# A change to a kernel

A Trainium2 kernel in raw Bass. Each change is traced through the code before it is run; then its result is given, and at the end why.

## The inputs

The reference program's inputs, by name, type and shape:

~~~text
x: float32 [32, 256, 128]
adj: float32 [32, 256, 256]
L0_gnn_w_se: float32 [3, 128]
L0_gnn_b_se: float32 [3]
L0_gnn_conv1_w: float32 [128, 128, 1]
L0_gnn_bn1_g: float32 [128]
L0_gnn_bn1_b: float32 [128]
L0_gnn_bn1_m: float32 [128]
L0_gnn_bn1_v: float32 [128]
L0_gnn_conv2_w: float32 [128, 128, 17]
L0_gnn_bn2_g: float32 [128]
L0_gnn_bn2_b: float32 [128]
L0_gnn_bn2_m: float32 [128]
L0_gnn_bn2_v: float32 [128]
L0_gnn_w_msg: float32 [128, 128]
L0_gnn_b_msg: float32 [128]
L0_gnn_w_ih: float32 [384, 256]
L0_gnn_b_ih: float32 [384]
L0_gnn_w_hh: float32 [384, 128]
L0_gnn_b_hh: float32 [384]
~~~

## The kernel

This version passes the check below. Parts that the changes do not touch are left out, as marked.

~~~python
from contextlib import ExitStack
import numpy as np
import concourse.bass as bass
from concourse import mybir
ALU = mybir.AluOpType
ACT = mybir.ActivationFunctionType
F32 = mybir.dt.float32
F32R = mybir.dt.float32r
P = 128
B = 32
N = 256
TAPS = 17
PAD = 8
# ... lines 14 to 16 left out
C = GB * N
PH = 4
NI = N // PH
J = (N + 2 * PAD) // PH
JP = PAD // PH
CH = 512
NC = C // CH
MB = N // P
NB = CH // P
TG = TAPS // 4
SL = GB * J
QS = SL // NC
RUN = QS - 4 * JP
KIND = 16
Q = GB // 4
MW = P + 4
D2, D3, H3, F0, F1, F2, F3, E1, E3 = range(9)
NS = 9
S01, S02, S13, S23, S0123 = range(4, 9)
NSUM = 5
PRODUCTS = [
    (H3, S0123, True), (D2, S02, True), (D3, S13, False),
    (E1, S01, True), (F0, 0, True), (F1, 1, False),
    (E3, S23, False), (F2, 2, False), (F3, 3, False),
]
NP = len(PRODUCTS)
G1, G2, B1, B2, M1, M2, V1, V2, BIR, BIZ, BHR, BHZ, BHN, BIN = range(14)
KNM = 14
NPAR = 15
ISD1, ISD2, SC1, SC2, SH1, SH2, TM1, TM2, BR, BZ, BH, NSC2 = range(12)
NVEC = 12
# ... lines 48 to 54 stand in the diff
        def sb(name, shape, dt=F32):
            return ctx.enter_context(nc.sbuf_tensor(name, shape, dt))
        def sem(name):
            return ctx.enter_context(nc.semaphore(name))
        x = sb("x", [P, C])
        xr = sb("xr", [P, 4, CH])
        xs, r = xr[:, 0:2, :], xr[:, 2:4, :]
        x_hi, x_lo = sb("x_hi", [P, C], F32R), sb("x_lo", [P, C], F32R)
        xn = sb("xn", [P, C // P, P])
        adj = sb("adj", [P, 2, 2, MB, N])
        H = sb("H", [P, PH, SL])
        EF = sb("EF", [P, 2, 10, QS])
        V_hi, V_lo = sb("V_hi", [P, NS, SL], F32R), sb("V_lo", [P, NS, SL], F32R)
        cw_hi = sb("cw_hi", [P, TAPS + NSUM * TG, P], F32R)
        cw_lo = sb("cw_lo", [P, TAPS + NSUM * TG, P], F32R)
        w_hl = sb("w_hl", [P, 2, NW, P], F32R)
        w_hi, w_lo = w_hl[:, 0], w_hl[:, 1]
        first = sb("first", [P, P + MW + NPAR])
        w_first, wm, cst = first[:, 0:P], first[:, P:P + MW], first[:, P + MW:]
        idn = sb("idn", [P, P])
        vec = sb("vec", [P, NVEC])
        bias_rows = sb("bias_rows", [P, MW])
        S = sb("S", [P, Q, MB, 4, 4])
# ... lines 78 to 83 left out
        ones_r, bmsg_r = m_hi[:, 0:P], m_hi[:, P:P + MW]
        z, hn = sb("z", [P, 2, CH]), sb("hn", [P, 2, CH])
# ... lines 86 to 93 left out
        P1_later = ef[:, 2 * CH:4 * CH].rearrange("p (c n) -> p c n", c=2)
        S_later = [hn[:, 0, :]] + [ef[:, (j % 2) * CH:(j % 2 + 1) * CH] for j in (1, 2)]
        S_first = [x[:, CH:2 * CH], xr[:, 0], xr[:, 1]]
# ... lines 97 to 100 left out
        tapsum = [x[:, i * CH:(i + 1) * CH].rearrange("p (g o) -> p g o", g=TG) for i in range(4)]
        tapsum.append(hn[:, 0, :].rearrange("p (g o) -> p g o", g=TG))
        last_tap = z[:, 1, 0:P].rearrange("p (g o) -> p g o", g=1)
        bmsg = z[0:2, 1, P:P + MW]
        w_hhr = z[:, 1, CH - P:CH]
        bank = [ctx.enter_context(nc.psum_tensor(f"bank{i}", [P, CH], F32)) for i in range(8)]
        conv1_bank = bank[0]
        msg_bank = [bank[1], bank[7]]
        lr_bank = [bank[6], bank[1]]
        turn_bank = [bank[6], bank[6], bank[6], bank[0]]
        turn_final_bank = [bank[0], bank[1]]
        r_bank, z_bank, in_bank, hn_bank = bank[2], bank[3], bank[4], bank[5]
        dist_bank = bank[2:6]
        nmp_bank = [bank[1], bank[0]]
# ... lines 115 to 121 stand in the diff
        adj_loaded = [sem(f"adj_loaded{s}") for s in range(2)]
        out_stored = [sem(f"out_stored{k}") for k in range(NC)]
        bias_loaded, taps_loaded = sem("bias_loaded"), sem("taps_loaded")
        first_loaded, gatesw_loaded = sem("first_loaded"), sem("gatesw_loaded")
        warm_ready = sem("warm_ready")
        pconst_ready, eps_added, pool_step = sem("pconst_ready"), sem("eps_added"), sem("pool_step")
        vec_ready, setup_step = sem("vec_ready"), sem("setup_step")
        whi_ready, small_ready, gatesw_ready = sem("whi_ready"), sem("small_ready"), sem("gatesw_ready")
        tapsum_ready, cwhi_ready, cw_ready = sem("tapsum_ready"), sem("cwhi_ready"), sem("cw_ready")
        xhi_ready, x_ready = sem("xhi_ready"), sem("x_ready")
        conv1_done, h_ready = sem("conv1_done"), sem("h_ready")
        rows_step, rows_ready = sem("rows_step"), sem("rows_ready")
        lr_done, lr_ready = sem("lr_done"), sem("lr_ready")
        msg_done, msg_ready = sem("msg_done"), sem("msg_ready")
# ... lines 136 to 142 left out
        bias_spread, bias_kept, bias_set = sem("bias_spread"), sem("bias_kept"), sem("bias_set")
# ... lines 144 to 156 left out
        def chunk(t, k):
            return t[:, k * CH:(k + 1) * CH]
        def nodes(t, b, mb):
            return t[:, b * N + mb * P:b * N + (mb + 1) * P]
        def both_blocks(bank):
            return bank[:, 0:MB * MW].rearrange("p (m c) -> p m c", m=MB)
        def part(t, s, k):
            return t[:, s, k * QS:(k + 1) * QS]
        def phase(t, c):
            return t[:, :].rearrange("p (k c m) -> p c k m", k=NC, c=PH)[:, c]
        def inner(c):
            return H[:, c, :].rearrange("p (k m) -> p k m", k=NC)[:, :, 2 * JP:2 * JP + RUN]
# ... lines 169 to 175 left out
        def _(sp):
            def load_x(g, k):
                sp.dma_start(chunk(x, k), xt_d[g, :, k * CH:(k + 1) * CH]).then_inc(x_loaded[k], 16)
            def load_xs(g, k):
                sp.dma_start(xs[:, k % 2], xt_d[g, :, k * CH:(k + 1) * CH]).then_inc(xs_loaded[k % 2], 16)
            def load_xn(g, k):
                sp.dma_start(xn[:, NB * k:NB * k + NB, :],
                             xn_d[g, :, NB * k:NB * k + NB, :]).then_inc(xn_loaded[k], 16)
            def load_adj(g, pair):
                sp.dma_start(adj[:, pair % 2], adj_d[g, pair]).then_inc(adj_loaded[pair % 2], 16)
            def store(g, k):
                sp.wait_ge(out_ready, 4 * g + k + 1)
                sp.dma_start(out_d[g, :, NB * k:NB * k + NB, :],
                             xn[:, NB * k:NB * k + NB, :]).then_inc(out_stored[k], 16)
            def store_last(g):
                def rows(a, b):
                    return out_d[g, :, a:b, :], xn[:, a:b, :]
                sp.wait_ge(out_ready, 4 * g + 1)
                sp.dma_start(*rows(0, NB)).then_inc(out_stored[0], 16)
                for k in (1, 2):
                    sp.wait_ge(act_out_ready, k)
                    sp.dma_start(*rows(NB * k, NB * k + NB)).then_inc(out_stored[k], 16)
                k = NC - 1
                sp.wait_ge(out_ready, 4 * g + 2)
                sp.dma_start(*rows(NB * k, NB * k + 2)).then_inc(out_stored[k], 16)
                sp.wait_ge(act_out_ready, 3)
                sp.dma_start(*rows(NB * k + 2, NB * k + NB)).then_inc(out_stored[k], 16)
            def load_adj_late(g, pair):
# ... lines 204 to 212 stand in the diff
            sp.dma_start(idn[:, :], idn_d[:, :]).then_inc(idn_loaded, 16)
            sp.dma_start(w_hhr, wsm_d[:, 0:P]).then_inc(hhr_loaded, 16)
            load_adj(0, 0)
            load_adj(0, 1)
            sp.wait_ge(cw_ready, 4)
            load_x(0, 0)
            load_x(0, 2)
            sp.wait_ge(prod_used, 2)
            load_x(0, 1)
            load_adj_late(0, 2)
            sp.wait_ge(cw_ready, 7)
            load_x(0, 3)
            sp.wait_ge(slot_diff, 4)
            sp.dma_start(w_rest, wsm_d[:, P:]).then_inc(gatesw_loaded, 16)
            load_adj_late(0, 3)
            sp.wait_ge(cw_ready, NP)
            for k in range(NC):
                load_xn(0, k)
            for s in range(2):
                sp.wait_ge(prod_used, 4 + 2 * s)
                load_xs(1, s)
            def group(g, more):
                for s in range(2):
                    sp.wait_ge(a_ready, 8 * g + 2 * s + 6)
                    load_adj(g + 1, s)
                for k in range(NC):
                    sp.wait_ge(diff_ready, 4 * g + k + 1)
                    load_x(g + 1, k)
                    if k < 2:
                        sp.wait_ge(msg_done, 8 * g + 2 * k + 10)
                        load_xs(g + 1, k + 2)
                if more:
                    for s in range(2):
                        sp.wait_ge(msg_done, 8 * g + 2 * s + 14)
                        load_xs(g + 2, s)
# ... lines 248 to 251 left out
                for k in range(NC):
                    sp.wait_ge(out_stored[k], 16 * g + 16)
                    load_xn(g + 1, k)
            with sp.Fori(0, NG - 2) as g:
                group(g, True)
            group(NG - 2, False)
            store_last(NG - 1)
            for k in range(NC):
                sp.wait_ge(out_stored[k], 16 * NG + (16 if k == NC - 1 else 0))
        @block.tensor
        def _(pe):
            def mm(out, lhs, rhs, start=False, stop=False):
                return nc.tensor.matmul(out, lhs, rhs, start=start, stop=stop, skip_group_check=True)
            def three(out, w_h, w_l, v_h, v_l, start, stop):
# ... lines 266 to 277 stand in the diff
                return mm(bank[:, 0:cols].rearrange("p (m c) -> p m c", c=MW), ones_r[:, :], rows, start=start)
# ... lines 279 to 289 stand in the diff
                    spread(bank, MB * MW, True)
                for mb in range(MB):
                    own = src.rearrange("p (n b) -> p b n", b=2)[:, b % 2, mb * P:(mb + 1) * P]
                    last = mm(out[:, mb], own, wm[:, :], stop=(mb == MB - 1))
# ... lines 294 to 302 stand in the diff
                        last = nc.tensor.transpose(out[:, i * N + mb * P:i * N + (mb + 1) * P],
                                                   f32(U[:, i, mb]).rearrange("p b k -> p (b k)"), idn[:, :])
                last.then_inc(lr_done, 1)
            def distances(g, q, first=False):
                pe.wait_ge(lr_ready, 2 * g + q + 1)
                if q == 1:
# ... lines 309 to 314 stand in the diff
                        last = mm(dist_bank[i][:, mb * N:(mb + 1) * N], LR[rows, 0, mb * P:(mb + 1) * P],
                                  LR[rows, 1, :], start=True, stop=True)
                        if mb == MB - 1:
                            last.then_inc(dist_done, 1)
            def gather(g, b, first):
                pair = b // 2
# ... lines 321 to 328 stand in the diff
                    else:
                        pe.wait_ge(y_ready, 4 * g)
                elif b % 2 == 0:
                    pe.wait_ge(m_ready, 4 * g + pair - 1)
                for mb in range(MB):
                    last = mm(nmp_bank[pair % 2][:, :].rearrange("p (n b) -> p b n", b=2)[:, b % 2], msg[:, b, mb, :],
                              A[b % 4][:, mb * N:(mb + 1) * N], start=(b % 2 == 0 and mb == 0), stop=(mb == MB - 1))
                last.then_inc(nmp_done, 1)
            def conv2(g, n, first):
                slot, f, extra = PRODUCTS[n]
                if n == 0:
                    pe.wait_ge(h3_ready, 4 * g + 4)
                elif n == 1:
                    pe.wait_ge(va_ready, 4 * g + 4)
                if first and n >= 3:
                    pe.wait_ge(slot_lo, n - 2)
                elif n == 3:
# ... lines 346 to 349 left out
                    pe.wait_ge(y_ready, 4 * g - 1)
                if n == 1 and not first:
                    pe.wait_ge(msg_ready, 8 * g + 8)
                if n >= 2:
                    if (n - 2) % 3 == 0:
                        pe.wait_ge(s_ready, 3 * g + (n - 2) // 3 + 1)
                    else:
                        pe.wait_ge(prod_used, 6 * g + (n - 2) - (n - 2) // 3)
                for t in range(TG + extra):
                    w = 4 * t if t == TG else (4 * t + f if f < 4 else TAPS + TG * (f - 4) + t)
                    vh, vl = (V[:, slot, :].rearrange("p (k m) -> p k m", k=NC)[:, :, 2 * t:2 * t + RUN]
                              for V in (V_hi, V_lo))
                    last = three(conv2_bank[n % 2][:, :], cw_hi[:, w, :], cw_lo[:, w, :], vh, vl, t == 0,
                                 t == TG + extra - 1)
# ... lines 364 to 370 stand in the diff
                    pe.wait_ge(idn_loaded, 16)
                    turn_rows(0, 0, True)
                elif n == 2:
                    distances(0, 0, True)
                elif n == 3:
                    turn_rows(0, 1, True)
                    gather(0, 0, True)
                elif n == 4:
                    distances(0, 1)
                    gather(0, 1, True)
                elif n == 5:
                    gather(0, 2, True)
                    gather(0, 3, True)
                elif n == 6:
                    gather(0, 4, True)
                elif n == 7:
# ... lines 387 to 390 left out
            def mix_stage(g, first):
                for n in range(NP):
                    conv2(g, n, first)
                    if first:
                        first_between(n)
                    elif n == 0:
                        turn(g - 1, NC - 1, False)
                        pe.wait_ge(z_ready, 4 * g)
                        pe.wait_ge(hn_ready, 4 * g)
                        pe.wait_ge(narg_ready, 4 * g)
                        distances(g, 0)
                        pe.wait_ge(msg_ready, 8 * g + 7)
                        turn_rows(g, 1)
                    if n == 3 and not first:
                        distances(g, 1)
                    if n >= 1 and not first:
                        gather(g, n - 1, first)
            def gates(g, k, last):
# ... lines 409 to 414 stand in the diff
                if k >= 1:
                    pe.wait_ge(hn_ready, 4 * g + k)
                part(hn_bank, HHN, xk, start=True, stop=True)
                if k >= 1:
                    pe.wait_ge(z_ready, 4 * g + k)
                part(z_bank, HHZ, xk, start=True).then_inc(gx_done, 1)
                if k == NC - 1 and not last:
                    pe.wait_ge(y_ready, 4 * g + 2)
                    turn_rows(g + 1, 0)
                if k == 0:
                    pe.wait_ge(m_ready, 4 * g + 1)
                part(r_bank, IMR, mk)
                if k >= 1:
                    part(r_bank, ICR, ck, stop=True).then_inc(rhn_done, 1)
                if k == NC - 1 and not last:
                    conv1(g + 1, k)
# ... lines 431 to 436 left out
                if k < NC - 1 and not last:
                    conv1(g + 1, k)
# ... lines 439 to 443 left out
            def turn(g, k, last):
# ... lines 445 to 447 left out
                elif k in (1, 2):
                    pe.wait_ge(y_ready, 4 * g + k)
                elif k == NC - 1 and not last:
# ... lines 451 to 455 left out
            def gates_final(g):
                k = NC - 1
                xk, mk, ck = ((chunk(a, k), chunk(b, k)) for a, b in ((x_hi, x_lo), (m_hi, m_lo), (c_hi, c_lo)))
                def part(out, w, v, start=False, stop=False):
                    return three(out[:, :], w_hi[:, w, :], w_lo[:, w, :], v[0], v[1], start, stop)
# ... lines 461 to 482 left out
            def gru_stage(g, last):
                for k in range(NC):
                    if last and k == NC - 1:
                        gates_final(g)
                        turn_final(g)
                    else:
                        gates(g, k, last)
                        if k >= 1:
                            turn(g, k - 1, last)
                    if not last:
                        messages(g + 1, 2 * k)
                        messages(g + 1, 2 * k + 1)
            def warm(n):
                for _ in range(n):
# ... lines 497 to 508 stand in the diff
            with pe.Fori(0, NG - 1) as g:
                gru_stage(g, False)
                mix_stage(g + 1, False)
            gru_stage(NG - 1, True)
        @block.scalar
        def _(act):
            def v(c):
# ... lines 516 to 523 stand in the diff
                    act.wait_ge(gx_done, 4 * g + k - 3)
                nc.scalar.activation(chunk(x_hi, k), src, ACT.Copy).then_inc(xhi_ready, 1)
            def relu1(g, k, first=False):
                act.wait_ge(conv1_done, 4 * g + k + 1)
                src = (conv1_first_bank[k] if first else conv1_bank)[:, :].rearrange("p (c m) -> p c m", c=PH)
                dst = H[:, :, k * QS + 2 * JP:k * QS + 2 * JP + RUN]
# ... lines 530 to 536 stand in the diff
                if b < 2:
                    act.wait_ge(*((m_ready, 4 * g - 1), (prod_used, 6 * g - 1))[b])
                else:
                    act.wait_ge(msg_ready, 8 * g + b - 1)
                rows = bias_rows[:, :].rearrange("p (o d) -> p o d", o=1).broadcast_to([P, MB, MW])
# ... lines 542 to 548 stand in the diff
                    act.wait_ge(dist_done, 8 * g + 4)
                src = (lr_first_bank if first else lr_bank)[q]
                nc.scalar.activation(LR[:, :, :], src[:, :].rearrange("p (i n) -> p i n", i=2),
                                     ACT.Copy).then_inc(lr_ready, 1)
            def weights(g, b):
                act.wait_ge(dist_done, 8 * g + b + 1)
                if b >= 4:
                    act.wait_ge(nmp_done, 8 * g + b - 3)
                nc.scalar.activation(A[b % 4], dist_bank[b % 4][:, :], ACT.Exp).then_inc(exp_ready, 1)
            def sums_hi(g, pair):
                act.wait_ge(nmp_done, 8 * g + 2 * pair + 2)
                nc.scalar.activation(chunk(m_hi, pair), nmp_bank[pair % 2][:, :], ACT.Copy).then_inc(mhi_ready, 1)
            def h3_hi(g, k):
                act.wait_ge(h_ready, 4 * g + k + 1)
                nc.scalar.activation(part(V_hi, H3, k), part(H, 3, k), ACT.Copy).then_inc(h3hi_ready, 1)
            def d_hi(g, k):
                act.wait_ge(d_ready, 4 * g + k + 1)
                nc.scalar.activation(V_hi[:, D2:D3 + 1, k * QS:(k + 1) * QS], EF[:, k % 2, 8:10, :],
                                     ACT.Copy).then_inc(vahi_ready, 1)
            def slot_high(slot, src, done, n):
                act.wait_ge(done, n)
                nc.scalar.activation(V_hi[:, slot, :], src, ACT.Copy).then_inc(slot_hi, 1)
            def late_hi(g, k):
                act.wait_ge(ef_ready, 4 * g + k - 3)
                nc.scalar.activation(V_hi[:, F0:F3 + 1, k * QS:(k + 1) * QS], EF[:, k % 2, 4:8, :], ACT.Copy)
                nc.scalar.activation(V_hi[:, E1:E3 + 1, k * QS:(k + 1) * QS], odd_e(k), ACT.Copy).then_inc(vbhi_ready, 1)
            def shared(g, j, first):
# ... lines 576 to 580 left out
                src, dst = conv2_bank[(3 * j) % 2][:, :], (S_first if first else S_later)[j]
                nc.scalar.activation(dst, src, ACT.Identity,
# ... lines 583 to 586 left out
            def mix_stage(g, first):
                if first:
# ... lines 589 to 594 left out
                    act.wait_ge(hhr_ready, 1)
                    weights(g, 0)
                    weights(g, 1)
                    slot_high(F1, F_one, slot_diff, 2)
                    weights(g, 2)
                    weights(g, 3)
                    sum_hi(3)
                    slot_high(E3, E_all[:, 3], ehigh_ready, 1)
                    shared(g, 1, first)
                    operands(g, 1, True)
                    tap_hi(2)
                    slot_high(F2, F_one, slot_diff, 3)
                    tap_hi(3)
                    weights(g, 4)
# ... lines 609 to 614 stand in the diff
                    weights(g, 0)
                    weights(g, 1)
                    late_hi(g, 3)
                    shared(g, 0, first)
                    operands(g, 1)
                    weights(g, 2)
                    weights(g, 3)
                    sums_hi(g, 0)
                    shared(g, 1, first)
                    weights(g, 4)
                    sums_hi(g, 1)
                    weights(g, 5)
                relu2(g, 0)
                weights(g, 6)
# ... lines 629 to 634 stand in the diff
                relu2(g, 2)
                sums_hi(g, 3)
                relu2(g, 3)
            def normalise(g, k, js=range(NB)):
                act.wait_ge(shift_ready, k)
                for j in js:
                    n = NB * k + j
                    last = nc.scalar.activation(xn[:, n, :], xn[:, n, :], ACT.Identity, bias=shift[:, k, j:j + 1],
                                                scale=rstd[:, n:n + 1])
                last.then_inc(act_out_ready, 1)
            def gru_stage(g, last):
                for k in range(NC):
                    final = last and k == NC - 1
                    if not last:
                        split_x(g + 1, k, False)
# ... lines 650 to 660 left out
                    if not last:
                        relu1(g + 1, k)
                        h3_hi(g + 1, k)
# ... lines 664 to 668 left out
                    nc.scalar.activation(hn[:, k % 2, :], hn[:, k % 2, :], ACT.Tanh,
                                         bias=cst[:, BIN:BIN + 1]).then_inc(n_ready, 1)
                    if not last:
                        message(g + 1, 2 * k)
                        d_hi(g + 1, k)
                        if k < NC - 1:
                            set_bias(g + 1, 2 * k + 2)
                        message(g + 1, 2 * k + 1)
                    if final:
                        act.wait_ge(z_done, 4 * g + k + 1)
                        for h in range(2):
                            half = slice(h * N, (h + 1) * N)
                            nc.scalar.activation(z[:, k % 2, half], z_bank[:, half], ACT.Tanh, bias=v(BZ),
                                                 scale=0.5).then_inc(z_ready, 1)
# ... lines 683 to 692 stand in the diff
            def tap_hi(f):
                dst, src = (t[:, 0:TAPS - 1, :].rearrange("p (g k) o -> p g k o", k=4)[:, :, f] for t in (cw_hi, taps))
                nc.scalar.activation(dst, src, ACT.Copy).then_inc(cwhi_ready, 1)
            def gates_hi():
# ... lines 697 to 712 stand in the diff
            sum_hi(1)
            d_hi(0, 0)
            d_hi(0, 1)
            message(0, 2, True)
            message(0, 3, True)
            sum_hi(0)
            d_hi(0, 2)
            d_hi(0, 3)
            act.wait_ge(tapsum_ready, 3)
            sum_hi(2)
            act.wait_ge(hhr_loaded, 16)
            nc.scalar.activation(w_hi[:, 1, :], w_hhr, ACT.Copy).then_inc(whi_ready, 1)
            for b in range(4, 8):
                message(0, b, True)
# ... lines 727 to 734 left out
        def _(pool):
            def rsqrt(dst, src, eps, n):
                shape = [P, dst.shape[1]]
                nc.gpsimd.tensor_tensor(dst, src, eps.broadcast_to(shape), ALU.add).then_inc(eps_added, 1)
# ... lines 739 to 743 left out
            def step(dst, a, b, op):
                nc.gpsimd.tensor_tensor(dst, a, b, op).then_inc(pool_step, 1)
                steps[0] += 1
                pool.wait_ge(pool_step, steps[0])
# ... lines 748 to 750 left out
            pool.wait_ge(first_loaded, 16)
            rsqrt(pair(vec, ISD1), pair(cst, V1), pconst[:, 0:1], 1).then_inc(eps_added, 1)
            pool.wait_ge(eps_added, 2)
            step(pair(vec, SC1), pair(vec, ISD1), pair(cst, G1), ALU.mult)
            step(pair(vec, TM1), pair(vec, SC1), pair(cst, M1), ALU.mult)
# ... lines 756 to 758 left out
            step(pair(vec, TM1), pair(cst, BIR), pair(cst, BHR), ALU.add)
            step(pair(vec, BR), pair(vec, TM1), half_c.broadcast_to([P, 2]), ALU.mult)
# ... lines 761 to 771 left out
        def _(dve):
            steps = [0]
            def step(ins):
                steps[0] += 1
                ins.then_inc(setup_step, 1)
                dve.wait_ge(setup_step, steps[0])
            def v(c):
                return vec[:, c:c + 1]
            def con(c, n=P):
                return cst[0:n, c:c + 1]
            TT, TS, STT = nc.vector.tensor_tensor, nc.vector.tensor_scalar, nc.vector.scalar_tensor_tensor
            def setup_small():
                rows = H[:, :, :].rearrange("p c (k m) -> p (c k) m", k=NC)
                nc.vector.memset(f32(ones_r[:, :]), 0.0).then_inc(warm_ready, 1)
# ... lines 786 to 792 stand in the diff
                step(nc.vector.memset(f32(U[:, 1, :, :, SQH:SQL + 1]), 1.0))
                dve.wait_ge(whi_ready, 1)
                TT(w_lo[:, 0, :], w_first, f32(w_hi[:, 0, :]), ALU.subtract).then_inc(small_ready, 1)
            def setup_messages():
                dve.wait_ge(bias_loaded, 16)
                step(nc.vector.tensor_copy(bmsg_r[0:2, :], bmsg))
                dve.wait_ge(first_loaded, 16)
                STT(bmsg_r[0:2, :], f32(bmsg_r[0:2, :]), con(KNM, 2), bmsg, ALU.mult,
                    ALU.add).then_inc(small_ready, 1)
            def setup_bias():
                dve.wait_ge(vec_ready, 1)
                step(TS(v(NSC2), v(SC2), -1.0, None, ALU.mult))
            def setup_sum(i, a, b):
                t = taps[:, :, :].rearrange("p (g k) o -> p g k o", k=4)
                return TT(tapsum[i], t[:, :, a, :], t[:, :, b, :], ALU.add)
            def setup_hhr_lo():
                dve.wait_ge(whi_ready, 2)
                TT(w_lo[:, 1, :], w_hhr, f32(w_hi[:, 1, :]), ALU.subtract).then_inc(hhr_ready, 1)
            def setup_gates_lo():
                dve.wait_ge(whi_ready, 3)
                TT(w_lo[:, NF:, :], w_rest.rearrange("p (a b) -> p a b", b=P), f32(w_hi[:, NF:, :]),
                   ALU.subtract).then_inc(gatesw_ready, 1)
            lo_sums, hi_sums = (c[:, TAPS:, :].rearrange("p (s g) o -> p s g o", g=TG) for c in (cw_lo, cw_hi))
            def setup_sum_lo(s, n):
                dve.wait_ge(cwhi_ready, n)
                return TT(lo_sums[:, s], tapsum[s], f32(hi_sums[:, s]), ALU.subtract)
            def setup_last_tap_lo(n):
                dve.wait_ge(cwhi_ready, n)
                return TT(cw_lo[:, TAPS - 1:TAPS, :], last_tap, f32(cw_hi[:, TAPS - 1:TAPS, :]),
                          ALU.subtract)
            def setup_tap_lo(f, n):
                dve.wait_ge(cwhi_ready, n)
                dst, src, hi = (t[:, 0:TAPS - 1, :].rearrange("p (g k) o -> p g k o", k=4)[:, :, f]
# ... lines 826 to 834 stand in the diff
                at = a * SL + q * QS + 2
                return flat[:, at:at + n * SL].rearrange("p (a b) -> p a b", a=n)[:, :, 0:QS]
            def early_differences(g, k):
                dve.wait_ge(h_ready, 4 * g + k + 1)
                TT(EF[:, k % 2, 8, :], part(H, 2, k), part(H, 3, k), ALU.subtract)
                TT(EF[:, k % 2, 9, :], part(H, 3, k), shifted(0, 1, k)[:, 0], ALU.subtract).then_inc(d_ready, 1)
            def h3_lo(g, k):
                dve.wait_ge(h3hi_ready, 4 * g + k + 1)
                TT(part(V_lo, H3, k), part(H, 3, k), f32(part(V_hi, H3, k)), ALU.subtract).then_inc(h3_ready, 1)
            def d_lo(g, k):
                cols = slice(k * QS, (k + 1) * QS)
                dve.wait_ge(vahi_ready, 4 * g + k + 1)
                TT(V_lo[:, D2:D3 + 1, cols], EF[:, k % 2, 8:10, :], f32(V_hi[:, D2:D3 + 1, cols]),
                   ALU.subtract).then_inc(va_ready, 1)
# ... lines 849 to 861 left out
            def slot_low(slot, src, n):
                dve.wait_ge(slot_hi, n)
                TT(V_lo[:, slot, :], src, f32(V_hi[:, slot, :]), ALU.subtract).then_inc(slot_lo, 1)
            def late_differences_e(g, k):
                cols = slice(k * QS, (k + 1) * QS)
                TT(EF[:, k % 2, 0:2, :], H[:, 0:2, cols], H[:, 2:4, cols], ALU.subtract)
                TT(EF[:, k % 2, 2:4, :], H[:, 2:4, cols], shifted(0, 2, k), ALU.subtract).then_inc(e_ready, 1)
            def late_differences_f(g, k):
                dve.wait_ge(e_ready, 4 * g + k - 3)
                first_e = EF[:, k % 2, :, :].rearrange("p a b -> p (a b)")[:, 2:QS + 2]
                TT(EF[:, k % 2, 7, :], EF[:, k % 2, 3, :], first_e, ALU.subtract)
                TT(EF[:, k % 2, 4:7, :], EF[:, k % 2, 0:3, :], EF[:, k % 2, 1:4, :], ALU.subtract).then_inc(ef_ready, 1)
            def late_lo(g, k):
                cols = slice(k * QS, (k + 1) * QS)
# ... lines 876 to 879 left out
            def rows(g, q, first=False):
                dve.wait_ge(msg_ready, 8 * g + 4 * q + 4)
# ... lines 882 to 910 left out
            def sums_lo(g, pair):
                dve.wait_ge(mhi_ready, 4 * g + pair + 1)
                TT(chunk(m_lo, pair), nmp_bank[pair % 2][:, :], f32(chunk(m_hi, pair)),
                   ALU.subtract).then_inc(m_ready, 1)
            def product(g, j, side, first):
# ... lines 916 to 922 left out
                src, shr = conv2_bank[n % 2][:, :], (S_first if first else S_later)[j]
                STT(dst, grid(src), v(NSC2 if side else SC2), grid(shr), ALU.mult, ALU.add).then_inc(prod_used, 1)
# ... lines 925 to 965 left out
            def final_chunk(g):
# ... lines 967 to 978 left out
                TT(rk, chunk(x, k), hk, ALU.subtract).then_inc(diff_ready, 1)
# ... lines 980 to 986 left out
                for h in range(2):
                    rows = xn[:, NB * k + 2 * h:NB * k + 2 * h + 2, :]
# ... lines 989 to 991 left out
                    src = turn_final_bank[h][:, h * N:(h + 1) * N].rearrange("p (a d) -> p a d", a=2)
                    STT(rows, rows, 4.0, src, ALU.mult, ALU.add).then_inc(y_ready, 1)
# ... lines 994 to 1003 left out
            def mix_stage(g, prev):
# ... lines 1005 to 1013 left out
                if not first:
                    rows(g, 1)
                if first:
                    rows(g, 0, first)
# ... lines 1018 to 1022 left out
                    rows(g, 1, first)
# ... lines 1024 to 1055 left out
                    stats_done(1)
                    mask(g, 3)
                    norm_mean(0)
                    norm_mean(1)
                    norm_stats(prev, 2)
                    norm_stats(prev, 3)
                    stats_done(3)
                    sums_lo(g, 0)
                    norm_mean(2)
                    norm_mean(3)
                    normalise(prev, 0)
                    normalise(prev, 1)
                product(g, 1, 0, first)
                mask(g, 4)
                for k in range(NC):
# ... lines 1071 to 1076 stand in the diff
                if first:
                    slot_low(F3, F_one, 6)
                    setup_tap_lo(3, 10).then_inc(cw_ready, 1)
                conv_sum(g, 1, first)
# ... lines 1081 to 1086 stand in the diff
                mask(g, 7)
# ... lines 1088 to 1096 stand in the diff
                for k in range(NC):
                    if last and k == NC - 1:
                        final_chunk(g)
                        continue
                    rk, zk, hk = r[:, k % 2, :], z[:, k % 2, :], hn[:, k % 2, :]
                    if last and k == 2:
                        normalise(g, 0)
                    if not last and k == 0:
                        split_x(g + 1, 0, False)
                    if not last and k == 2:
                        rows(g + 1, 0)
                    dve.wait_ge(r_ready, 4 * g + k + 1)
                    dve.wait_ge(hn_ready, 4 * g + k + 1)
                    STT(hk, rk, 1.0, hk, ALU.add, ALU.mult).then_inc(gated_ready, 1)
                    if not last and k in (1, 2):
                        late_lo(g + 1, k - 1)
                    if not last and k == NC - 1:
                        early_differences(g + 1, k)
                        h3_lo(g + 1, k)
# ... lines 1116 to 1120 left out
                    if not last and k < NC - 1:
                        early_differences(g + 1, k)
                        h3_lo(g + 1, k)
                    dve.wait_ge(n_ready, 4 * g + k + 1)
                    TT(rk, chunk(x, k), hk, ALU.subtract).then_inc(diff_ready, 1)
                    if not last and k < 2:
                        late_differences_e(g + 1, k)
                    dve.wait_ge(diff_ready, 4 * g + k + 1)
                    dve.wait_ge(z_ready, 4 * g + k + 1)
                    STT(rk, zk, -1.0, rk, ALU.add, ALU.mult).then_inc(f_ready, 1)
                    if last and k >= 1:
                        norm_stats(g, k - 1)
                        dve.wait_ge(stats_ready, 4 * g + k)
                        norm_mean(k - 1)
                    if not last:
                        if k < 2:
                            late_differences_f(g + 1, k)
                        if k < NC - 1:
# ... lines 1139 to 1161 stand in the diff
            setup_sum_lo(1, 3).then_inc(cw_ready, 1)
            for k in (0, 1):
                d_lo(0, k)
            for k in (2, 3):
                dve.wait_ge(va_ready, k - 1)
                early_differences(0, k)
            setup_sum(2, 1, 3).then_inc(tapsum_ready, 1)
            for k in (2, 3):
                d_lo(0, k)
            setup_sum_lo(2, 5).then_inc(cw_ready, 1)
            dve.wait_ge(va_ready, NC)
            slots_e_low()
            mix_stage(0, None)
            with dve.Fori(0, NG - 1) as g:
# ... lines 1176 to 1218 left out
~~~

## The check

Each version is built for the chip and then run in the instruction-level simulator with its race detector on. The run must end, and the outputs must be finite and agree with the reference within bounds. A version can fail by a data race, a semaphore race, a deadlock, NaN or inf, wrong values, a read of memory that it has not written, or a refusal by the build. The simulator fills memory that was never written with NaN and refuses most reads of bytes that still belong to an earlier tile.

## Change 1, to the kernel above

~~~diff
--- before.py
+++ after.py
@@ -48,7 +48,7 @@
 W1, HHR, HHZ, HHN, ICR, ICZ, ICN, IMR, IMZ, IMN = range(10)
 NW = 10
 NF = 2
-WARM = 14
+WARM = 10, 4
 SQH, SQL = 12, 13
 def build(nc, xt_d, xn_d, adj_d, first_d, wsm_d, wcv_d, idn_d, bmsg_d, out_d):
     with ExitStack() as ctx:
@@ -115,7 +115,7 @@
         conv2_bank = [bank[6], bank[7]]
         conv1_first_bank = [bank[0], bank[2], bank[3], bank[4]]
         lr_first_bank = [bank[5], bank[0]]
-        msg_first_bank = [bank[1], bank[0], bank[2], bank[3]]
+        msg_first_bank = [bank[1], bank[0], bank[2], bank[3], bank[4], bank[5]]
         x_loaded = [sem(f"x_loaded{k}") for k in range(NC)]
         xs_loaded = [sem(f"xs_loaded{s}") for s in range(2)]
         xn_loaded = [sem(f"xn_loaded{k}") for k in range(NC)]
@@ -204,9 +204,6 @@
                 sp.wait_ge(a_ready, 8 * g + 2 * pair - 2)
                 load_adj(g, pair)
             sp.dma_start(first[:, :], first_d[:, :]).then_inc(first_loaded, 16)
-            load_xs(0, 0)
-            rest = xr[:, 1:4, :].rearrange("p k n -> p (k n)")
-            sp.dma_start(rest, xt_d[0, :, CH:]).then_inc(xs_loaded[1], 16)
             sp.dma_start(bmsg, bmsg_d[:, :]).then_inc(bias_loaded, 16)
             sp.dma_start(taps[:, :, :], wcv_d[:, 0:TAPS - 1, :]).then_inc(taps_loaded, 16)
             sp.dma_start(last_tap, wcv_d[:, TAPS - 1:TAPS, :]).then_inc(taps_loaded, 16)
@@ -266,12 +263,14 @@
                 mm(out, w_h, v_h, start=start)
                 mm(out, w_h, v_l)
                 return mm(out, w_l, v_h, stop=stop)
-            def conv1(g, k, first=False):
+            def conv1_first(k):
+                pe.wait_ge(xs_loaded[min(k, 1)], 16)
+                mm(conv1_first_bank[k][:, :], w_first, xr[:, k], start=True, stop=True).then_inc(conv1_done, 1)
+            def conv1(g, k):
                 pe.wait_ge(x_ready, 4 * g + k + 1)
-                if k >= 1 and not first:
+                if k >= 1:
                     pe.wait_ge(h_ready, 4 * g + k)
-                out = conv1_first_bank[k] if first else conv1_bank
-                three(out[:, :], w_hi[:, W1, :], w_lo[:, W1, :], chunk(x_hi, k), chunk(x_lo, k),
+                three(conv1_bank[:, :], w_hi[:, W1, :], w_lo[:, W1, :], chunk(x_hi, k), chunk(x_lo, k),
                       True, True).then_inc(conv1_done, 1)
             def spread(bank, cols, start):
                 rows = bmsg_r[:, :].rearrange("p (o d) -> p o d", o=1).broadcast_to([P, cols // MW, MW])
@@ -279,11 +278,11 @@
             def messages(g, b, first=False):
                 if not first:
                     pe.wait_ge(bias_set, 8 * g + b - 7)
-                elif b >= 4:
-                    pe.wait_ge(msg_ready, b - 3)
-                elif b >= 1:
+                elif b >= 6:
+                    pe.wait_ge(msg_ready, b - 5)
+                elif 1 <= b <= NC:
                     pe.wait_ge(h_ready, b)
-                bank, k = msg_first_bank[b % 4] if first else msg_bank[b % 2], b // 2
+                bank, k = msg_first_bank[b % 6] if first else msg_bank[b % 2], b // 2
                 out = both_blocks(bank)
                 src = xr[:, k] if first else xs[:, k % 2]
                 if first:
@@ -294,9 +293,11 @@
                 last.then_inc(msg_done, 1)
             def keep_bias():
                 pe.wait_ge(msg_ready, 5)
-                spread(msg_bank[0], MW, True).then_inc(bias_spread, 1)
+                spread(msg_first_bank[4], MW, True).then_inc(bias_spread, 1)
             def turn_rows(g, q, first=False):
                 pe.wait_ge(rows_ready, 2 * g + q + 1)
+                if first and q == 0:
+                    pe.wait_ge(msg_ready, 6)
                 out = (lr_first_bank if first else lr_bank)[q]
                 for i in range(2):
                     for mb in range(MB):
@@ -309,6 +310,7 @@
                     pe.wait_ge(exp_ready, 8 * g + 4)
                 elif first:
                     pe.wait_ge(msg_ready, 8)
+                    pe.wait_ge(bias_kept, 1)
                 for mb in range(MB):
                     for i in range(4):
                         rows = slice(32 * i, 32 * i + KIND)
@@ -321,8 +323,6 @@
                 pe.wait_ge(a_ready, 8 * g + b + 1)
                 if b == 0:
                     pe.wait_ge(lr_ready, 2 * g + (1 if first else 2))
-                    if first:
-                        pe.wait_ge(bias_kept, 1)
                 elif b == 2:
                     if first:
                         pe.wait_ge(lr_ready, 2)
@@ -364,7 +364,7 @@
                 last.then_inc(conv2_done, 1)
             def first_between(n):
                 if n == 0:
-                    for b in range(4, 8):
+                    for b in range(6, 8):
                         messages(0, b, True)
                     keep_bias()
                 elif n == 1:
@@ -409,6 +409,7 @@
                 xk, mk, ck = ((chunk(a, k), chunk(b, k)) for a, b in ((x_hi, x_lo), (m_hi, m_lo), (c_hi, c_lo)))
                 def part(out, w, v, start=False, stop=False):
                     return three(out[:, :], w_hi[:, w, :], w_lo[:, w, :], v[0], v[1], start, stop)
+                pe.wait_ge(x_ready, 4 * g + k + 1)
                 if k >= 1:
                     pe.wait_ge(r_ready, 4 * g + k)
                 part(r_bank, HHR, xk, start=True)
@@ -497,12 +498,14 @@
                     mm(bank[7][:, :], ones_r[:, :], ones_r[:, :].rearrange("p (o d) -> p o d", o=1).broadcast_to([P, 4, P]),
                        start=True, stop=True)
             pe.wait_ge(warm_ready, 2)
-            warm(WARM)
-            pe.wait_ge(small_ready, 1)
-            for k in range(NC):
-                conv1(0, k, True)
+            warm(WARM[0])
+            pe.wait_ge(first_loaded, 16)
+            conv1_first(0)
+            warm(WARM[1])
+            for k in (1, 2, 3):
+                conv1_first(k)
             pe.wait_ge(small_ready, 2)
-            for b in range(4):
+            for b in range(6):
                 messages(0, b, True)
             mix_stage(0, True)
             pe.wait_ge(gatesw_ready, 1)
@@ -516,8 +519,8 @@
                 return vec[:, c:c + 1]
             def split_x(g, k, first):
                 if first:
-                    act.wait_ge(xs_loaded[min(k, 1)], 16)
-                    src = xr[:, k]
+                    act.wait_ge(x_loaded[k], 16)
+                    src = chunk(x, k)
                 else:
                     act.wait_ge(xs_loaded[k % 2], 32 * g + 16 * (k // 2))
                     src = xs[:, k % 2]
@@ -530,7 +533,7 @@
                 nc.scalar.activation(dst, src, ACT.Relu, bias=v(SH1), scale=v(SC1)).then_inc(h_ready, 1)
             def message(g, b, first=False):
                 act.wait_ge(msg_done, 8 * g + b + 1)
-                out = both_blocks(msg_first_bank[b % 4] if first else msg_bank[b % 2])
+                out = both_blocks(msg_first_bank[b % 6] if first else msg_bank[b % 2])
                 nc.scalar.activation(msg[:, b], out[:, :, 0:P], ACT.Relu)
                 nc.scalar.activation(S[:, b // 4, :, b % 4, :], out[:, :, P:MW], ACT.Copy).then_inc(msg_ready, 1)
             def set_bias(g, b):
@@ -542,7 +545,7 @@
                 nc.scalar.activation(both_blocks(msg_bank[b % 2]), rows, ACT.Copy).then_inc(bias_set, 1)
             def keep_bias():
                 act.wait_ge(bias_spread, 1)
-                nc.scalar.activation(bias_rows[:, :], msg_bank[0][:, 0:MW], ACT.Copy).then_inc(bias_kept, 1)
+                nc.scalar.activation(bias_rows[:, :], msg_first_bank[4][:, 0:MW], ACT.Copy).then_inc(bias_kept, 1)
             def operands(g, q, first=False):
                 act.wait_ge(lr_done, 2 * g + q + 1)
                 if q == 1:
@@ -609,6 +612,8 @@
                     sums_hi(g, 0)
                     weights(g, 5)
                     slot_high(F3, F_one, slot_diff, 4)
+                    split_x(0, 0, True)
+                    split_x(0, 1, True)
                     sums_hi(g, 1)
                 else:
                     late_hi(g, 2)
@@ -629,6 +634,9 @@
                 shared(g, 2, first)
                 relu2(g, 1)
                 weights(g, 7)
+                if first:
+                    split_x(0, 2, True)
+                    split_x(0, 3, True)
                 if first:
                     gates_hi()
                 sums_hi(g, 2)
@@ -683,10 +691,11 @@
                         normalise(g, 1)
                         normalise(g, 2)
                         normalise(g, 3, (2, 3))
+            act.dma_start(xr[:, 0], xt_d[0, :, 0:CH]).then_inc(xs_loaded[0], 16)
+            rest = xr[:, 1:4, :].rearrange("p k n -> p (k n)")
+            act.dma_start(rest, xt_d[0, :, CH:]).then_inc(xs_loaded[1], 16)
             act.wait_ge(first_loaded, 16)
             nc.scalar.activation(w_hi[:, 0, :], w_first, ACT.Copy).then_inc(whi_ready, 1)
-            split_x(0, 0, True)
-            split_x(0, 1, True)
             sums = cw_hi[:, TAPS:, :].rearrange("p (s g) o -> p s g o", g=TG)
             def sum_hi(s):
                 nc.scalar.activation(sums[:, s], tapsum[s], ACT.Copy).then_inc(cwhi_ready, 1)
@@ -697,16 +706,16 @@
                 act.wait_ge(gatesw_loaded, 16)
                 nc.scalar.activation(w_hi[:, NF:, :], w_rest.rearrange("p (a b) -> p a b", b=P),
                                      ACT.Copy).then_inc(whi_ready, 1)
+            act.wait_ge(warm_ready, 3)
             act.wait_ge(bn1_ready, 1)
             relu1(0, 0, True)
             h3_hi(0, 0)
             for k in (1, 2, 3):
                 relu1(0, k, True)
+                h3_hi(0, k)
             act.wait_ge(tapsum_ready, 1)
             sum_hi(4)
             nc.scalar.activation(cw_hi[:, TAPS - 1:TAPS, :], last_tap, ACT.Copy).then_inc(cwhi_ready, 1)
-            for k in (1, 2, 3):
-                h3_hi(0, k)
             message(0, 0, True)
             message(0, 1, True)
             act.wait_ge(tapsum_ready, 2)
@@ -786,7 +795,7 @@
                 dve.wait_ge(warm_ready, 1)
                 nc.vector.memset(f32(ones_r[0:2, :]), 1.0).then_inc(warm_ready, 1)
                 nc.vector.memset(rows[:, :, 0:2 * JP], 0.0)
-                nc.vector.memset(rows[:, :, 2 * JP + RUN:QS], 0.0)
+                nc.vector.memset(rows[:, :, 2 * JP + RUN:QS], 0.0).then_inc(warm_ready, 1)
                 nc.vector.memset(f32(U[:, :, :, :, :]), 0.0)
                 step(nc.vector.memset(f32(bmsg_r[:, :]), 0.0))
                 nc.vector.memset(f32(U[:, 0, :, :, SQH + 2:SQL + 3]), 1.0)
@@ -826,9 +835,8 @@
                                 for t in (cw_lo, taps, cw_hi))
                 return TT(dst, src, f32(hi), ALU.subtract)
             def split_x(g, k, first):
-                if not (first and k >= 2):
-                    dve.wait_ge(xhi_ready, 4 * g + k + (1 if first else -1))
-                src = xr[:, k] if first else xs[:, k % 2]
+                dve.wait_ge(xhi_ready, 4 * g + k + 1)
+                src = chunk(x, k) if first else xs[:, k % 2]
                 TT(chunk(x_lo, k), src, f32(chunk(x_hi, k)), ALU.subtract).then_inc(x_ready, 1)
             def shifted(a, n, q):
                 flat = H[:, :, :].rearrange("p a b -> p (a b)")
@@ -1071,6 +1079,8 @@
                     dve.wait_ge(x_loaded[k], 16 * g + 16)
                 conv_sum(g, 0, first)
                 norm(normalise, prev, 2)
+                if first:
+                    split_x(0, 0, True)
                 sums_lo(g, 1)
                 product(g, 1, 1, first)
                 mask(g, 5)
@@ -1081,6 +1091,8 @@
                 conv_lo(g, 0)
                 mask(g, 6)
                 norm(normalise, prev, 3)
+                if first:
+                    split_x(0, 1, True)
                 sums_lo(g, 2)
                 conv_lo(g, 1)
                 product(g, 2, 0, first)
@@ -1088,9 +1100,13 @@
                 if first:
                     setup_gates_lo()
                 conv_sum(g, 2, first)
+                if first:
+                    split_x(0, 2, True)
                 conv_lo(g, 2)
                 product(g, 2, 1, first)
                 conv_sum(g, 3, first)
+                if first:
+                    split_x(0, 3, True)
                 sums_lo(g, 3)
                 conv_lo(g, 3)
             def gru_stage(g, last):
@@ -1139,23 +1155,17 @@
                             split_x(g + 1, k + 1, False)
                         d_lo(g + 1, k)
             setup_small()
-            split_x(0, 0, True)
-            dve.wait_ge(xs_loaded[1], 16)
-            for k in (2, 3):
-                step(nc.vector.tensor_copy(chunk(x_hi, k), xr[:, k]))
-            for k in (1, 2, 3):
-                split_x(0, k, True)
             setup_messages()
             h3_lo(0, 0)
             dve.wait_ge(taps_loaded, 32)
             setup_sum(0, 0, 1)
             step(setup_sum(3, 2, 3))
             TT(tapsum[4], tapsum[0], tapsum[3], ALU.add).then_inc(tapsum_ready, 1)
+            for k in (1, 2, 3):
+                h3_lo(0, k)
             setup_sum(1, 0, 2).then_inc(tapsum_ready, 1)
             setup_sum_lo(4, 1)
             setup_last_tap_lo(2).then_inc(cw_ready, 1)
-            for k in (1, 2, 3):
-                h3_lo(0, k)
             for k in (0, 1):
                 early_differences(0, k)
             setup_bias()
~~~

### Trace

1. The hunks in order.
 - `WARM` becomes the pair 10, 4.
 - `msg_first_bank` grows to six banks: 1, 0, 2, 3, 4, 5.
 - SP drops the loads of `xr`; ACT now issues them, on `xs_loaded[0]` and `xs_loaded[1]`.
 - PE: `conv1_first(k)` is one fp32 matmul of `w_first` and `xr[:, k]` into banks 0, 2, 3, 4.
 - PE: `messages` has new waits, `keep_bias` uses bank 4, `turn_rows` waits `msg_ready` 6, and `bias_kept` moves to `distances`.
 - PE: `gates` gains a wait on `x_ready`.
 - ACT and DVE: the first `split_x` reads `x` instead of `xr` and moves into the mix stage; `h3_hi` and `h3_lo` move earlier; the setup `step` copies into `x_hi` go.
 - `warm_ready` gets a third increment.

2. Loads of `xr`. ACT issues `xr[:, 0]` (+16 on `xs_loaded[0]`) and the rest (+16 on `xs_loaded[1]`). `conv1_first(0)` waits `xs_loaded[0]` 16, the others `xs_loaded[1]` 16. SP's next increments of these semaphores come from `load_xs(1, s)` after `prod_used` 4 and 6. Those follow conv2 products, which PE issues after the `conv1_first` waits. The later wait `32 * g + 16 * (k // 2)` is called with g+1=1, k=0: 32, which is 16 from group 0 plus 16 from `load_xs(1,0)`. For k=2 it is 48. The counts remain as before.

3. Who still orders readers of `xr` against overwrites? `S_first` writes `x[:, CH:2CH]`, `xr[:, 0]` and `xr[:, 1]`. Messages b=0..3 read `xr` 0 and 1; `shared(0,1)` comes after ACT's message copies, which wait `msg_done`. `conv1_first` reads end before `relu1` waits `conv1_done`. The old DVE and ACT readers are gone. This closes. `load_xs(1, s)` writes xr slots 0 and 1 and needs `S_first` consumed; `prod_used` 4 and 6 match j=1 and j=2, unchanged.

4. `x` as the source of the first split. `load_x(0,0)` and `(0,2)` follow `cw_ready` 4, `(0,1)` follows `prod_used` 2 and `(0,3)` follows `cw_ready` 7. ACT's `split_x(0,0)` and `(0,1)` come after `slot_high(F3)` and wait `x_loaded[k]` 16. Could ACT block the producers of those loads? `prod_used` 2 needs products of j=0, both sides, which need `conv2` n=0,1 and shared 0, all earlier. `load_x(0,1)` precedes `load_adj_late(0,2)` on SP, so nothing later gates it. `split_x(0,2)` and `(0,3)` sit after `weights(g, 7)`. `load_x(0,3)` needs `cw_ready` 7.

5. `cw_ready` 7 against ACT at `split_x(0,3)`. The tap-low increments depend on `cwhi_ready` counts from ACT `tap_hi`, which precede `weights(g, 4)`. DVE's `setup_tap_lo(3, 10)` is the ninth and stands before `conv_sum(g,1)`. DVE already waits `x_loaded[k]` 16 for all k in the loop at its own `conv_sum(g, 0)`, as that hunk's context shows. ACT's waits at `split_x` 0 and 1 come before `sums_hi(1)`. Does DVE need more from ACT first? DVE's `split_x(0,0)` waits `xhi_ready` 1, and it comes before `sums_lo(g,1)` waiting `mhi_ready` 2; ACT gives `xhi_ready` before that. DVE's `split_x(0,1)` waits `xhi_ready` 2, given together. DVE's `split_x(0,2)` waits 3: ACT gives it after `shared(g, 2)`, `relu2(g, 1)` and `weights(g, 7)`.

6. Is there a cycle with DVE waiting for 3? ACT's `weights(g, 7)` needs `dist_done` 8 and `nmp_done` 4. `dist_done` is PE `distances(0,1)`, at n=4. `shared(g,2)` waits for conv2 n=6, whose products 4 and lower come earlier on DVE. `relu2(g, 1)` needs `conv_sum(g,1)` or `conv_lo(g,1)`, both before DVE's new wait. `sums_hi(g,2)` follows the splits on ACT and DVE's `sums_lo(g,2)` waits `mhi_ready` 3. DVE order is `split_x(0,1)`, `sums_lo(g,2)`, `conv_lo(g,1)`, `product(g,2,0)`, `mask(g,7)`, `setup_gates_lo`, `conv_sum(g,2)`, `split_x(0,2)`. So ACT must pass `relu2(g,1)` while DVE is at `sums_lo(g,2)`, which comes before `conv_lo(g,1)`. In the unchanged code `sums_hi(g,2)` also follows `relu2(g,1)` on ACT, so `relu2` must depend on `conv_sum(g,1)` only. The new ACT splits wait only for `x_loaded`, whose full set DVE had already awaited. No cycle.

7. `x` regions overwritten? `tapsum` occupies `x` chunks 0..3, with sums made in setup. The SP waits `cw_ready` 4 and 7 and `prod_used` 2 guard those and are unchanged. `S_first[0]` is `x` chunk 1, loaded after `prod_used` 2. The first splits only read `x`, and `conv_sum` reads what the same waits cover. Does anything overwrite `x` before they end? `load_x(1, k)` waits `diff_ready` k+1. DVE is in order and its reads precede; ACT's read k preceded `xhi_ready`, which DVE awaited. Closed. `x_hi` and `x_lo` of group 0: the aliases left out could overlap `x_hi` (`ef`, `taps`, `H`-like views).

8. `x_hi`, `x_lo` aliases. Left-out lines among 78 to 100 could alias `taps` or `w_rest` there, but formerly both buffers were live from setup, so no other early user could occupy them. Moving these writes later, within that lifetime, adds no overlap with another buffer.

9. PE use of split x. Formerly `conv1(0,k)` waited `x_ready` 4; now `gates(0,k)` waits `x_ready` 4g+k+1, by hand 1, 2, 3, 4. For NG > 1, ACT in the gru stage runs `split_x(1, 0)` over `x_hi` chunk 0 with a wait `gx_done` 4g+k-3=1 after g(0,0)'s reads. DVE's x_lo write follows `xhi_ready` 5: `4*1+0+1`. The old non-first formula was 4g+k-1 with g=1,k=0: 3, hmm-free arithmetic: the old ACT gave only `xhi_ready` for chunks 0 and 1 in setup, so 2+1=3. Now ACT gives four, and 5 fits.

10. `gates_final` is the one left without a printed new wait; with NG > 1 its `x_ready` came from `conv1(g)`. Its chunk 3 for g=NG-1 was awaited in `conv1(g,3)`. Closed.

11. PSUM banks. Conv1 banks: 0, 2, 3, 4. Messages b=0 bank 1, b=1 bank 0, b=2 bank 2, b=3 bank 3, b=4 bank 4, b=5 bank 5. Waits `h_ready` b for b=1..4 (NC=4): relu1(b-1) freed banks 0, 2, 3, 4. Bank 5 is unused. b=6 uses bank 1, waiting `msg_ready` 1; b=7 bank 0, waiting 2. Warm uses bank 7 only, on PE. `keep_bias` uses bank 4 after `msg_ready` 5, message 4 out of it.

12. `turn_rows(0,0)` writes bank 5 after `msg_ready` 6. `turn_rows(0,1)` writes bank 0, `lr_first_bank[1]`, issued at n=3, after `distances(0,0)` waited `msg_ready` 8. `distances(0,0)` writes banks 2 to 5: bank 4 needs `bias_kept` 1, now waited; bank 5 needs `lr_ready` 1, waited. `gather(0,0)` writes bank 1 after that. Bank 6 and 7 belong to conv2.

13. Deadlock over order at startup. ACT's `message(0,4..7)` comes last in setup, while `keep_bias` on ACT sits left out. PE's `conv2` n=0 waits `h3_ready` 4: DVE `h3_lo` 1..3 need `h3hi_ready`, which ACT gives with relu1 before `sum_hi(4)`; DVE sends `tapsum_ready` 1 before. ACT's wait for `tapsum_ready` 1 follows all `h3_hi`. DVE's `h3_lo(0,0)` needs relu1(0,0), needing `bn1_ready`, `conv1_done` and `warm_ready` 3. `warm_ready` 3 is DVE's pad memset, and it covers both memsets on one queue if they complete in order. Good.

14. `warm_ready` counts: PE waits 2, DVE waits 1, ACT waits 3. Increment 3 is not waited by DVE after increment 2, but both come from one engine, in order. A threshold of 2 is met only by the first two. The old path ordered ACT's `H` accesses against the memsets by `small_ready`; now `warm_ready` 3 does so. DVE's own reads of pads in `early_differences` follow `h_ready`, which ACT gives after 3.

15. New fp32 matmul: `w_first` and `xr` are F32, N 512, one bank. K=128 and M=128. The `messages` matmuls already use fp32 `xr`. `msg` needs `small_ready` 2: step 15's count is `small_ready` 1 from `w_lo`, 2 from `bmsg_r`. `w_lo[:, 0]` is first used in `conv1(1,0)`, after wait 2. `w_hi[:, 0]` is implied by it.

16. U memsets and rows(0,0): DVE is in order; `step(...)` remains. The step count is internal. The removed steps `tensor_copy` also waited `setup_step`, with no foreign waiter printed. `setup_bias` keeps its `vec_ready` wait.

17. `relu1` k against `h3_hi` order, `early_differences(0, 0)` on DVE: EF slot reuse is guarded by `va_ready`. PE's removed wait on `h3` is none. `last_tap` (z[:,1,0:P]) and `bmsg` are untouched.

18. Forecast: no printed line is left open. The riskiest new access is PE's distances into banks 4 and 5, closed by `pe.wait_ge(bias_kept, 1)` and `lr_ready` 1. Second is ACT's read of `x`, closed by `x_loaded[k]` 16. The residual risk lies in the left-out `relu2` and alias lines. A pass is expected.

Verdict before the run: it passes the check (chance of passing: 73 in 100).

### Result

The version passed the check.

## Why change 1 passed

A near version failed with a data race:

~~~text
PsumBankConflict: PSUM bank conflict (core 0): PE WRITE(bank5) and the earlier Activation READ(bank5) both use PSUM bank 5, partitions 0-31, and nothing orders them: the earlier instruction is Activation instruction #33 and engine PE is only synchronized with Activation instructions through #31.
Prior Instruction I-1225 : ACT Activation out=[dt.float32@S_set+36:[[64, 128], [16, 2], [1, 4]]] in=[dt.float32@bank5_set+128:[[512, 128], [132, 2], [1, 4]], 0, 1, 0] func=ActivationFunctionType.Copy  update:S[msg_ready]++1
[cut]
~~~

From that version to this one:

~~~diff
--- before.py
+++ after.py
@@ -297,4 +297,6 @@
             def turn_rows(g, q, first=False):
                 pe.wait_ge(rows_ready, 2 * g + q + 1)
+                if first and q == 0:
+                    pe.wait_ge(msg_ready, 6)
                 out = (lr_first_bank if first else lr_bank)[q]
                 for i in range(2):
~~~

The easiest break is bank 5. `msg_first_bank` now ends in `bank[5]`, so message 5 lands there. `lr_first_bank[0]` is also `bank[5]`, and `turn_rows(0, 0, True)` writes it in the `n == 1` branch of `first_between`.

Without the added wait, PE has synchronized with too little of ACT. `rows(0, 0)` waits `msg_ready` 4, messages 6 and 7 wait 1 and 2, and `keep_bias` waits 5. Value 5 covers message 4, not message 5. Each message is two activations, and only the second increments `msg_ready`.

The near version's message fits. The earlier read is #33, `bank5_set+128` with `[132, 2], [1, 4]`, which is the `out[:, :, P:MW]` copy. PE is synchronized only through #31, two activations earlier. The printed part of the message does not show the PE instruction. The added wait stands directly before the transposes in `turn_rows`, the next printed writes of bank 5, and with it the version passed.

The line `pe.wait_ge(msg_ready, 6)` orders that copy before the write. It cannot deadlock on message 5, because `for b in range(6)` issues that message before `mix_stage(0, True)`.

The message states the checker's rule. The Trainium skill's PSUM page says two engines on one bank and quadrant at once collide, and asks for semaphore guards by bank. The simulator pass does not settle chip behaviour; not run there.

The trace in hindsight. The forecast was right. Step 12 decided it: bank 5 is written after `msg_ready` 6. It does not work out that the other waits reach only 5, and step 18 ranks the distances writes as riskier.

Step 4 is false in "need `conv2` n=0,1 and shared 0": products of j=0 are n=1 and n=2, so `prod_used` 2 needs n=0, 1 and 2. That does not reopen a cycle, as all three precede the new splits. Step 9 is false in "Formerly `conv1(0,k)` waited `x_ready` 4": the removed first-pass calls waited `4 * g + k + 1`, which is 1 to 4 for k = 0 to 3. The new waits in `gates` use the same formula, so its conclusion stands.

Step 8 rests on left-out alias lines, and step 6 infers what `relu2` waits for from left-out lines. The pass shows no fault from either in the simulator. No second fault was named.

To carry over. When first-pass messages are spread over more PSUM banks, find the next writer of each added bank and check that its semaphore threshold covers the last read of that bank, not just the message before it.
